# A change to a kernel

A Trainium2 kernel in Tile for eight cores. Each change is traced through the code before it is run; then its result is given, and at the end why.

## The inputs

From the reference program:

~~~python
kernel_name = 'mk_perceiver_d1_seqx_r2_e246e9'
~~~

The reference program's inputs, by name, type and shape, before any split over the cores:

~~~text
x: bfloat16 [8, 64, 512]
ctx_1024: bfloat16 [8, 1601, 512]
L0_xattn_Wq: bfloat16 [512, 512]
L0_xattn_bq: bfloat16 [512]
L0_xattn_Wk: bfloat16 [512, 512]
L0_xattn_bk: bfloat16 [512]
L0_xattn_Wv: bfloat16 [512, 512]
L0_xattn_bv: bfloat16 [512]
L0_xattn_Wo: bfloat16 [512, 512]
L0_xattn_bo: bfloat16 [512]
L0_attn_Wk: bfloat16 [512, 64]
L0_attn_Wv: bfloat16 [512, 64]
L0_attn_Wq: bfloat16 [8, 512, 64]
L0_attn_Wp: bfloat16 [512, 512]
L0_attn_bp: bfloat16 [512]
L0_ffn_rW: bfloat16 [512, 8]
L0_ffn_rb: bfloat16 [8]
L0_ffn_W1: bfloat16 [8, 512, 2048]
L0_ffn_b1: bfloat16 [8, 2048]
L0_ffn_W2: bfloat16 [8, 2048, 512]
L0_ffn_b2: bfloat16 [8, 512]
L0_ffn_sW1: bfloat16 [2, 512, 2048]
L0_ffn_sb1: bfloat16 [2, 2048]
L0_ffn_sW2: bfloat16 [2, 2048, 512]
L0_ffn_sb2: bfloat16 [2, 512]
~~~

## The kernel

This version passes the check below.

~~~python
import concourse.bass as bass
from concourse import mybir
from concourse.masks import make_identity
F32 = mybir.dt.float32
BF = mybir.dt.bfloat16
ACT = mybir.ActivationFunctionType
ALU = mybir.AluOpType
AX = mybir.AxisListType
CORES = ("core_a", "core_b", "hbm")
PAIR4 = ("core_b", "hbm")
E = 512
NKV = 1601
NT = 13
NEG = -1.0e30
EPS = 1e-5
CAP = 256
NB = CAP // 128
CUT = 256
PARTS = (slice(0, CUT), slice(CUT, E))
WIDTH = (CUT, E - CUT)
def input_shard_spec():
    return {
        "x": (CORES, None, None),
        "ctx_1024": (CORES, None, None),
        "L0_ffn_W1": (CORES, None, None),
        "L0_ffn_b1": (CORES, None),
        "L0_ffn_W2": (CORES, None, None),
        "L0_ffn_b2": (CORES, None),
        "L0_ffn_sW1": ("core_a", None, PAIR4),
        "L0_ffn_sb1": ("core_a", PAIR4),
        "L0_ffn_sW2": ("core_a", PAIR4, None),
    }
def kv_rows(i):
    return 128 if i < 12 else 65
def kernel(tc, ins, outs):
    nc = tc.nc
    out = outs[0]
    g = ins
    pid = nc.vector.partition_id()
    nc.scalar.preload_act_table_set("natural_log_exp_and_others")
    with (
        tc.sbuf_pool(name="const", bufs=1) as cp,
        tc.sbuf_pool(name="wts", bufs=1) as wp,
    ):
        ident = cp.tile([128, 128], BF, name="ident")
        make_identity(nc, ident[:])
        ones = cp.tile([1, 128], BF, name="ones")
        nc.gpsimd.memset(ones[:], 1.0)
        eps = cp.tile([64, 1], F32, name="eps")
        nc.gpsimd.memset(eps[:], EPS)
        x_sb = cp.tile([65, E], BF, name="x_sb")
        id1 = cp.tile([65, 64], BF, name="id1")
        nc.gpsimd.tensor_copy(id1[0:64, :], ident[0:64, 0:64])
        nc.gpsimd.memset(id1[64:65, :], 1.0)
        ctxT = wp.tile([128, 4, NT * 128], BF, name="ctxT")
        def load_T(t, name, lo=0, hi=E):
            nc.sync.dma_start_transpose(t[:, :, lo:hi], g[name][lo:hi, :])
        def load_ctx(lo, hi):
            nc.sync.dma_start_transpose(ctxT[:, :, lo:hi], g["ctx_1024"][0, lo:hi, :])
        nc.sync.dma_start(out=x_sb[0:64, :], in_=g["x"][0, :, :])
        wkT, wqT, wvT, woT = (wp.tile([128, 4, E], BF, name="T_" + n) for n in ("wk", "wq", "wv", "wo"))
        load_T(wkT, "L0_xattn_Wk", 0, 256)
        load_ctx(0, 256)
        load_T(wqT, "L0_xattn_Wq", 0, 256)
        load_T(wkT, "L0_xattn_Wk", 256, 512)
        load_T(wqT, "L0_xattn_Wq", 256, 512)
        load_ctx(256, 512)
        load_ctx(512, 1024)
        load_T(wvT, "L0_xattn_Wv")
        load_ctx(1024, 1536)
        load_ctx(1536, NKV - 1)
        nc.sync.dma_start(
            out=ctxT[:, :, NKV - 1], in_=g["ctx_1024"][0, NKV - 1, :].rearrange("(o p) -> p o", p=128)
        )
        load_T(woT, "L0_xattn_Wo")
        def bcast(name, ap, n):
            t = cp.tile([n, E], BF, name=name)
            nc.gpsimd.dma_start(out=t[:], in_=ap.partition_broadcast(n))
            return t
        def row(name, ap, eng=nc.sync):
            t = cp.tile([1, E], BF, name=name)
            eng.dma_start(out=t[:], in_=ap)
            return t
        def cols(name, ap, n, eng=nc.sync):
            t = cp.tile([128, n], BF, name=name)
            eng.dma_start(out=t[:], in_=ap.rearrange("(o p) -> p o", p=128))
            f = cp.tile([128, n], F32, name=name + "f")
            nc.gpsimd.tensor_copy(f[:], t[:])
            return f
        bq = row("bq", g["L0_xattn_bq"][:][None, :], nc.gpsimd)
        bk = cols("bk", g["L0_xattn_bk"][:], 4, nc.gpsimd)
        bv = cols("bv", g["L0_xattn_bv"][:], 4)
        bvb = cp.tile([128, 4, 64], BF, name="bvb")
        nc.gpsimd.tensor_copy(bvb[:], bv[:, :, None].broadcast_to([128, 4, 64]))
        nc.sync.dma_start(out=x_sb[64:65, :], in_=g["L0_xattn_bo"][:][None, :])
        bp = row("bp", g["L0_attn_bp"][:][None, :])
        b1 = cols("b1", g["L0_ffn_b1"][0, :], 16)
        sb1 = cols("sb1", g["L0_ffn_sb1"][0, :], 4)
        b2 = cp.tile([128, E], BF, name="b2")
        nc.sync.dma_start(out=b2[:], in_=g["L0_ffn_b2"][0, :].partition_broadcast(128))
        sb2 = cp.tile([2, E], BF, name="sb2")
        nc.sync.dma_start(out=sb2[:], in_=g["L0_ffn_sb2"][:, :])
        halves = cp.tile([2, 64], BF, name="halves")
        nc.gpsimd.memset(halves[:], 0.5)
        rb = cp.tile([128, 8], BF, name="rb")
        nc.sync.dma_start(out=rb[:], in_=g["L0_ffn_rb"][:].partition_broadcast(128))
        awk = wp.tile([128, 4, 2, 64], BF, name="awk")
        for h2 in range(2):
            nc.sync.dma_start(out=awk[:, :, h2, :], in_=g["L0_attn_Wk"][:, :].rearrange("(k p) d -> p k d", p=128))
        awv = wp.tile([128, 4, 64], BF, name="awv")
        nc.sync.dma_start(out=awv[:], in_=g["L0_attn_Wv"][:, :].rearrange("(k p) d -> p k d", p=128))
        awq = wp.tile([128, 4, 8, 64], BF, name="awq")
        for k in range(4):
            nc.sync.dma_start(
                out=awq[:, k, :, :],
                in_=g["L0_attn_Wq"][:, k * 128 : (k + 1) * 128, :].rearrange("h p d -> p h d"),
            )
        awp = wp.tile([128, 4, E], BF, name="awp")
        nc.sync.dma_start(out=awp[:], in_=g["L0_attn_Wp"][:, :].rearrange("(k p) d -> p k d", p=128))
        rw = wp.tile([128, 4, 8], BF, name="rw")
        nc.sync.dma_start(out=rw[:], in_=g["L0_ffn_rW"][:, :].rearrange("(k p) d -> p k d", p=128))
        sw1 = wp.tile([128, 4, E], BF, name="sw1")
        nc.sync.dma_start(out=sw1[:], in_=g["L0_ffn_sW1"][0, :, :].rearrange("(k p) d -> p k d", p=128))
        sw2 = wp.tile([128, 4, E], BF, name="sw2")
        nc.sync.dma_start(out=sw2[:], in_=g["L0_ffn_sW2"][0, :, :].rearrange("(k p) d -> p k d", p=128))
        w1 = wp.tile([128, 4, 2048], BF, name="w1")
        for k in range(4):
            nc.sync.dma_start(out=w1[:, k, :], in_=g["L0_ffn_W1"][0, k * 128 : (k + 1) * 128, :])
        w2 = wp.tile([128, 16, E], BF, name="w2")
        for k in range(0, 16, 4):
            nc.sync.dma_start(
                out=w2[:, k : k + 4, :],
                in_=g["L0_ffn_W2"][0, k * 128 : (k + 4) * 128, :].rearrange("(k p) d -> p k d", p=128),
            )
        mine = [cp.tile([128, 2, 64], BF, name=f"mine{i}") for i in range(2)]
        every = [cp.tile([128, 8, 2, 64], BF, name=f"every{i}") for i in range(2)]
        x2b = cp.tile([64, E], BF, name="x2b")
        V, A, T = nc.vector, nc.scalar, nc.tensor
        def layernorm(pool, src, tag):
            st = pool.tile([64, 2, 6], F32, name="st_" + tag)
            mv = pool.tile([64, 2], F32, name="mv_" + tag)
            for hf in range(2):
                V.bn_stats(out=st[:, hf, :], in_=src[hf][:])
            V.bn_aggr(out=mv[:], in_=st[:])
            rs = pool.tile([64, 1], F32, name="rs_" + tag)
            lv = pool.tile([64, 1], F32, name="lv_" + tag)
            A.activation(lv[:], mv[:, 1:2], ACT.Ln, bias=eps[:])
            A.activation(rs[:], lv[:], ACT.Exp, scale=-0.5)
            nm = pool.tile([64, 1], F32, name="nm_" + tag)
            V.scalar_tensor_tensor(nm[:], mv[:, 0:1], -1.0, rs[:], op0=ALU.mult, op1=ALU.mult)
            ya = pool.tile([64, 256], BF, name="ya_" + tag)
            yb = pool.tile([64, 256], BF, name="yb_" + tag)
            A.activation(yb[:], src[1][:], ACT.Identity, bias=nm[:], scale=rs[:])
            V.tensor_scalar(ya[:], src[0][:], mv[:, 0:1], rs[:], op0=ALU.subtract, op1=ALU.mult)
            return ya, yb
        with (
            tc.sbuf_pool(name="xa", bufs=1) as xp,
            tc.sbuf_pool(name="xs", bufs=3) as sp,
            tc.psum_pool(name="pmm", bufs=2) as pm,
            tc.manual_schedule(
                engines={mybir.EngineType.PE, mybir.EngineType.Activation, mybir.EngineType.DVE}
            ),
        ):
            def fill(w, m, n, tag="sc"):
                if n == 0:
                    return
                junk = pm.tile([128, 512], F32, name="junk", tag=tag, bufs=5 if tag == "sc" else 2)
                for _ in range(n):
                    T.matmul(
                        junk[0 : w.shape[1], 0 : m.shape[1]], w, m, start=True, stop=True, skip_group_check=True
                    )
            def copy(eng, dst, src):
                if eng is A:
                    A.copy(dst, src)
                else:
                    V.tensor_copy(dst, src)
            zero = xp.tile([128, 512], BF, name="zero")
            V.memset(zero[:], 0.0)
            vv = xp.tile([128, NT, 16, 34], BF, name="v")
            V.memset(vv[:, :, :, 32:34], 1.0)
            qbd = xp.tile([128, 4, 4, 64], BF, name="qbd")
            V.memset(qbd[:], 0.0)
            kT = xp.tile([128, 4, NT * 128], BF, name="kT")
            def k_job(lo, w, o, eng, tag="mm"):
                p = pm.tile([128, 512], F32, name="mm_k", tag=tag, bufs=5 if tag == "sc" else 2)
                for k in range(4):
                    T.matmul(
                        p[:, 0:w],
                        wkT[:, k, o * 128 : (o + 1) * 128],
                        ctxT[:, k, lo : lo + w],
                        start=k == 0,
                        stop=k == 3,
                    )
                def evac():
                    if eng is A:
                        A.activation(kT[:, o, lo : lo + w], p[:, 0:w], ACT.Identity, bias=bk[:, o : o + 1])
                    else:
                        V.tensor_scalar(kT[:, o, lo : lo + w], p[:, 0:w], bk[:, o : o + 1], None, op0=ALU.add)
                return eng, evac
            def k_last():
                lo, w = 1536, NKV - 1536
                p = pm.tile([128, 4, w], F32, name="mm_kl", tag="mm")
                for o in range(4):
                    for k in range(4):
                        T.matmul(
                            p[:, o, :],
                            wkT[:, k, o * 128 : (o + 1) * 128],
                            ctxT[:, k, lo : lo + w],
                            start=k == 0,
                            stop=k == 3,
                        )
                return V, lambda: V.tensor_tensor(
                    kT[:, :, lo : lo + w], p[:], bk[:, :, None].broadcast_to([128, 4, w]), op=ALU.add
                )
            def v_job(i, eng):
                r = kv_rows(i)
                p = pm.tile([128, 512], F32, name="mm_v", tag="mm")
                for k in range(4):
                    T.matmul(
                        p[0:r, :],
                        ctxT[:, k, i * 128 : i * 128 + r],
                        wvT[:, k, :],
                        start=k == 0,
                        stop=k == 3,
                    )
                return eng, lambda: copy(
                    eng, vv[0:r, i, :, 0:32], p[0:r, :].rearrange("p (a d) -> p a d", d=32)
                )
            fill(zero[:, 0:128], zero[:], 9)
            xa0, xb0 = layernorm(xp, [x_sb[0:64, 0:256], x_sb[0:64, 256:512]], "0")
            pq_ = [pm.tile([128, 2, 64], F32, name=f"mm_q{i}", tag="sc", bufs=5) for i in range(2)]
            for o in range(4):
                T.matmul(
                    pq_[o // 2][:, o % 2, :],
                    bq[:, o * 128 : (o + 1) * 128],
                    ones[:, 0:64],
                    start=o % 2 == 0,
                    stop=False,
                    skip_group_check=True,
                )
            k_job(0, 256, 0, A)[1]()
            xT = xp.tile([128, 4, 64], BF, name="xT")
            p = pm.tile([128, 4, 64], BF, name="mm_x", tag="sc", bufs=5)
            for c in range(4):
                T.transpose(p[:, c, :], (xa0, xb0)[c // 2][:, (c % 2) * 128 : (c % 2) * 128 + 128], ident[0:64, 0:64])
            V.tensor_copy(xT[:], p[:])
            k_job(0, 256, 1, V)[1]()
            def q_part(f, eng):
                for o in range(2):
                    for k in range(4):
                        T.matmul(
                            pq_[f][:, o, :],
                            wqT[:, k, 256 * f + o * 128 : 256 * f + (o + 1) * 128],
                            xT[:, k, :],
                            start=False,
                            stop=o == 1 and k == 3,
                            skip_group_check=True,
                        )
                return eng, lambda: q_evac(f)
            def q_evac(f):
                for j in range(4):
                    sl = slice(32 * j, 32 * j + 32)
                    A.activation(qbd[sl, 2 * f : 2 * f + 2, j, :], pq_[f][sl], ACT.Copy, scale=32.0**-0.5)
            q_part(0, A)[1]()
            fill(zero[:, 0:128], zero[:], 1)
            av = pm.tile([128, 8, 33], F32, name="av", tag="av", bufs=1)
            U = 2 * NT
            stiles = {}
            psc = {}
            rtiles = {}
            def unit(u):
                return (u % 2, u // 2) if u < 4 else (u // 2, u % 2)
            def unit_of(i, hf):
                return 2 * hf + i if i < 2 else 2 * i + hf
            def sc(u):
                i, hf = unit(u)
                r = kv_rows(i)
                pp = pm.tile([128, 512], F32, name="sc", tag="sc", bufs=5)
                for gg in range(2):
                    gi = hf * 2 + gg
                    T.matmul(
                        pp[0:r, gg * 256 : gg * 256 + 256],
                        kT[:, gi, i * 128 : i * 128 + r],
                        qbd[:, gi, :, :],
                        start=True,
                        stop=True,
                    )
                psc[u] = pp
            ttiles = {}
            ltiles = {}
            def relu_neg(u):
                r = kv_rows(unit(u)[0])
                t = sp.tile([128, 512], BF, name="t")
                V.tensor_scalar(t[0:r], psc[u][0:r], -1.0, 0.0, op0=ALU.mult, op1=ALU.max)
                ttiles[u] = t
            def log1p(u):
                r = kv_rows(unit(u)[0])
                ln = sp.tile([128, 512], F32, name="ln")
                A.activation(ln[0:r], ttiles[u][0:r], ACT.Ln, bias=1.0)
                ltiles[u] = ln
            def recip(u):
                r = kv_rows(unit(u)[0])
                rr = sp.tile([128, 512], BF, name="rr")
                A.activation(rr[0:r], ltiles[u][0:r], ACT.Exp, scale=-1.0)
                rtiles[u] = rr
            def post(u):
                r = kv_rows(unit(u)[0])
                s = sp.tile([128, 512], BF, name="s", bufs=20)
                V.scalar_tensor_tensor(s[0:r], psc[u][0:r], 1.0, rtiles[u][0:r], op0=ALU.add, op1=ALU.max)
                stiles[u] = s
            def attend(i):
                r = kv_rows(i)
                for a in range(16):
                    h2 = 64 * (a % 8 // 4)
                    T.matmul(
                        av[h2 : h2 + 64, a // 8 * 4 + a % 4, :],
                        stiles[unit_of(i, a // 8)][0:r, (a % 8) * 64 : (a % 8) * 64 + 64],
                        vv[0:r, i, a, 0:33],
                        start=(i == 0 and a in (0, 4)),
                        stop=(i == NT - 1 and a >= 8 and a % 4 == 3),
                        skip_group_check=True,
                    )
            mask = cp.tile([128, 4, 64], BF, name="mask")
            nc.gpsimd.memset(mask[:], 0.0)
            for h2 in range(2):
                nc.gpsimd.affine_select(
                    out=mask[64 * h2 : 64 * h2 + 64],
                    in_=mask[64 * h2 : 64 * h2 + 64],
                    compare_op=ALU.is_ge,
                    fill=NEG,
                    base=0,
                    pattern=[[0, 4], [-1, 64]],
                    channel_multiplier=1,
                )
            q2 = xp.tile([128, 4, 2, 64], BF, name="q2")
            nc.gpsimd.memset(q2[:], 0.0)
            k2 = xp.tile([128, 64], BF, name="k2")
            iota = cp.tile([128, CAP], BF, name="iota")
            nc.gpsimd.iota(
                iota[:], pattern=[[1, CAP]], base=0, channel_multiplier=0, allow_small_or_imprecise_dtypes=True
            )
            onesq = cp.tile([128, 128], BF, name="onesq")
            nc.gpsimd.memset(onesq[:], 1.0)
            tri = cp.tile([128, 128], BF, name="tri")
            nc.gpsimd.affine_select(
                out=tri[:],
                in_=onesq[:],
                compare_op=ALU.is_ge,
                fill=0.0,
                base=-1,
                pattern=[[1, 128]],
                channel_multiplier=-1,
            )
            fold = cp.tile([128, 4, 64], BF, name="fold")
            nc.gpsimd.memset(fold[:], 0.0)
            for j in range(4):
                for r in range(8):
                    nc.gpsimd.affine_select(
                        out=fold[:, j, 16 * j : 16 * j + 16],
                        in_=fold[:, j, 16 * j : 16 * j + 16],
                        compare_op=ALU.not_equal,
                        fill=1.0,
                        base=-16 * r,
                        pattern=[[-1, 16]],
                        channel_multiplier=1,
                    )
            sw2h = cp.tile([128, 4, E], BF, name="sw2h")
            nc.gpsimd.tensor_scalar(sw2h[:], sw2[:], 0.5, None, op0=ALU.mult)
            xacc = []
            def acc(w, m, start=False, halves=(0, 1)):
                for hf in halves:
                    T.matmul(
                        xacc[hf][:],
                        w,
                        m[:, 256 * hf : 256 * hf + 256],
                        start=start,
                        stop=False,
                        skip_group_check=True,
                    )
            def start_residual():
                for hf in range(2):
                    xacc.append(pm.tile([64, 256], F32, name=f"xacc{hf}", tag="mm"))
                acc(id1[:], x_sb, start=True)
                for c in range(4):
                    acc(bvb[:, c, :], woT[:, c, :])
            jobs = []
            def add_k(lo, w, *os):
                for o in os:
                    jobs.append((1.05, "K", lambda o=o: k_job(lo, w, o, V if o == 2 else A)))
            def add_v(*idx):
                for i in idx:
                    jobs.append((1.05, i, lambda i=i: v_job(i, V if i % 3 == 1 or i == 12 else A)))
            add_k(512, 512, 0, 1, 2, 3)
            add_v(0, 1)
            add_k(1024, 512, 0, 1, 2, 3)
            add_v(2, 3, 4, 5)
            jobs.append((0.55, "K", k_last))
            add_v(6, 7, 8, 9, 10, 11, 12)
            sc(0)
            relu_neg(0)
            sc(1)
            k_job(0, 256, 2, V)[1]()
            log1p(0)
            q_part(1, A)[1]()
            kl = k_job(0, 256, 3, V)
            relu_neg(1)
            kl[1]()
            recip(0)
            sc(2)
            sc(3)
            pend = [("K", *k_job(256, 256, o, (V, A)[o])) for o in range(2)]
            STEP = sum(j[0] for j in jobs) / (U - 1)
            done = 0.0
            ready = set()
            nav = 0
            for u in range(U + 1):
                if u + 1 < U:
                    log1p(u + 1)
                old, pend = pend, []
                if u + 1 == U - 1:
                    recip(u + 1)
                for _, eng, e in old:
                    if eng is A:
                        e()
                if u + 1 < U - 1:
                    recip(u + 1)
                if u >= 1:
                    post(u - 1)
                if u + 2 < U:
                    relu_neg(u + 2)
                for name, eng, e in old:
                    if eng is V:
                        e()
                    ready.add(name)
                if 1 <= u < U - 3:
                    sc(u + 3)
                if u == 0:
                    pend = [("K", *k_job(256, 256, o, (V, A)[o - 2])) for o in (2, 3)]
                elif jobs and done < (u + 1) * STEP:
                    cost, name, f = jobs.pop(0)
                    done += cost
                    pend.append((name, *f()))
                elif u == U - 1:
                    start_residual()
                last = min(nav + 2, NT - 2) if nav < NT - 1 else NT - 1
                if all(i in ready for i in range(nav, last + 1)) and 2 * last + 2 <= u:
                    for i in range(nav, last + 1):
                        attend(i)
                    nav = last + 1
            assert not jobs and not pend and nav == NT
            fill(woT[:, 0, 0:128], woT[:, 0, :], 2)
            rden = xp.tile([128, 8], F32, name="rden")
            V.reciprocal(rden[:], av[:, :, 32])
            cn = xp.tile([128, 8, 32], BF, name="cn")
            V.tensor_tensor(cn[:], av[:, :, 0:32], rden[:, :, None].broadcast_to([128, 8, 32]), op=ALU.mult)
            cT = xp.tile([128, 2, 128], BF, name="cT")
            p = pm.tile([128, 2, 128], BF, name="mm_ct", tag="sc", bufs=5)
            for hf in range(2):
                T.transpose(p[:, hf, :], cn[:, 4 * hf : 4 * hf + 4, :].rearrange("p a d -> p (a d)"), ident[:])
            V.tensor_copy(cT[:], p[:])
            fill(woT[:, 0, 0:128], woT[:, 0, :], 1)
            for hf in range(2):
                for c in range(4):
                    acc(cT[:, c // 2, (c % 2) * 64 : (c % 2) * 64 + 64], woT[:, c, :], halves=(hf,))
            fill(woT[:, 0, 0:128], woT[:, 0, :], 7)
            ya, yb = layernorm(xp, xacc, "1")
            yT = xp.tile([128, 4, 64], BF, name="yT")
            p = pm.tile([128, 4, 64], BF, name="p_yt", tag="sc", bufs=5)
            for c in range(4):
                T.transpose(p[:, c, :], (ya, yb)[c // 2][:, (c % 2) * 128 : (c % 2) * 128 + 128], ident[0:64, 0:64])
            V.tensor_copy(yT[:], p[:])
            pk = pm.tile([128, 64], F32, name="pk", tag="sc", bufs=5)
            pv = pm.tile([64, 64], F32, name="pv", tag="sc", bufs=5)
            pq = [pm.tile([128, 2, 64], F32, name=f"pq{i}", tag="sc", bufs=5) for i in range(2)]
            pS = pm.tile([128, 4, 64], F32, name="pS", tag="av", bufs=1)
            T.matmul(
                pS[:].rearrange("p a d -> p (a d)"),
                ident[:],
                mask[:].rearrange("p a d -> p (a d)"),
                start=True,
                stop=False,
                skip_group_check=True,
            )
            for a in range(4):
                for k in range(4):
                    T.matmul(
                        pq[a // 2][:, a % 2, :],
                        awq[:, k, 2 * a : 2 * a + 2, :].rearrange("p h d -> p (h d)"),
                        yT[:, k, :],
                        start=k == 0,
                        stop=k == 3,
                    )
            for k in range(4):
                T.matmul(
                    pk[:], awk[:, k].rearrange("p h d -> p (h d)"), yT[:, k, :], start=k == 0, stop=k == 3
                )
            for h2 in range(2):
                sl = slice(64 * h2, 64 * h2 + 64)
                V.tensor_scalar(q2[sl, 0:2, h2, :], pq[0][sl], 512.0**-0.5, None, op0=ALU.mult)
                A.activation(q2[sl, 2:4, h2, :], pq[1][sl], ACT.Copy, scale=512.0**-0.5)
            V.tensor_copy(k2[:], pk[:])
            for k in range(4):
                T.matmul(pv[:], yT[:, k, :], awv[:, k, :], start=k == 0, stop=k == 3)
            v_sb = xp.tile([64, 64], BF, name="v_sb")
            A.copy(v_sb[:], pv[:])
            for a in range(4):
                T.matmul(
                    pS[:, a, :],
                    q2[:, a].rearrange("p h t -> p (h t)"),
                    k2[:],
                    start=False,
                    stop=True,
                    skip_group_check=True,
                )
            acc(ones[:, 0:64], bp)
            fill(woT[:, 0, 0:128], woT[:, 0, :], 5)
            nmx = xp.tile([128, 4], F32, name="nmx")
            V.tensor_reduce(nmx[:], pS[:], axis=AX.X, op=ALU.max, negate=True)
            ex = [xp.tile([128, 2, 64], F32, name=f"ex{i}") for i in range(2)]
            sme = [xp.tile([128, 2], F32, name=f"sme{i}") for i in range(2)]
            rse = [xp.tile([128, 2], F32, name=f"rse{i}") for i in range(2)]
            pb = [xp.tile([128, 2, 64], BF, name=f"pb{i}") for i in range(2)]
            pT = [pm.tile([64, 2, 128], BF, name=f"pT{i}", tag="sc", bufs=5) for i in range(2)]
            pT_sb = [xp.tile([64, 2, 2, 64], BF, name=f"pT_sb{i}") for i in range(2)]
            po = [pm.tile([128, 2, 64], F32, name=f"po{i}", tag="sc", bufs=5) for i in range(2)]
            o_sb = [xp.tile([128, 2, 64], BF, name=f"o_sb{i}") for i in range(2)]
            for i in range(2):
                for a in range(2):
                    A.activation(
                        ex[i][:, a, :],
                        pS[:, 2 * i + a, :],
                        ACT.Exp,
                        bias=nmx[:, 2 * i + a : 2 * i + a + 1],
                        accum_out=sme[i][:, a : a + 1],
                    )
                V.reciprocal(rse[i][:], sme[i][:])
                V.tensor_tensor(pb[i][:], ex[i][:], rse[i][:, :, None].broadcast_to([128, 2, 64]), op=ALU.mult)
                for a in range(2):
                    T.transpose(pT[i][:, a, :], pb[i][:, a, :], ident[:])
            for i in range(2):
                copy((A, V)[i], pT_sb[i][:].rearrange("p a b d -> p (a b d)"), pT[i][:].rearrange("p a d -> p (a d)"))
                for h2 in range(2):
                    T.matmul(
                        po[i][64 * h2 : 64 * h2 + 64, :, :],
                        v_sb[:],
                        pT_sb[i][:, :, h2, :],
                        start=True,
                        stop=True,
                    )
                copy((A, V)[i], o_sb[i][:], po[i][:])
            for a in range(2):
                acc(o_sb[0][:, a, :], awp[:, a, :])
            for hf in range(2):
                for a in range(2):
                    acc(o_sb[1][:, a, :], awp[:, 2 + a, :], halves=(hf,))
            fill(woT[:, 0, 0:128], woT[:, 0, :], 7)
            za, zb = layernorm(xp, xacc, "2")
            for i in range(2):
                p = pm.tile([128, 2, 64], BF, name="p_zt", tag="sc", bufs=5)
                for c in range(2):
                    T.transpose(p[:, c, :], (za, zb)[i][:, c * 128 : c * 128 + 128], ident[0:64, 0:64])
                copy((V, A)[i], mine[i][:], p[:])
            acc(halves[:], sb2)
            fill(woT[:, 0, 0:128], woT[:, 0, :], 3)
            for hf in range(2):
                A.copy(x2b[:, 256 * hf : 256 * hf + 256], xacc[hf][:])
            nc.scalar.preload_act_table_set("gelu_and_others")
        with tc.collective(replica_groups=[list(range(8))], shared_outs=[t[:] for t in every], sems=2) as cc:
            ns = [
                cc.remote_dma_broadcast_einops(
                    every[i][:], mine[i][:], remote_sem=cc.sems[i], repeat="R p k t -> S p R k t"
                )
                for i in range(2)
            ]
            for i in range(2):
                cc.wait_inc(cc.sems[i], ns[i], acquire=[every[i][:]])
        with (
            tc.sbuf_pool(name="fo", bufs=1) as fp,
            tc.sbuf_pool(name="fa", bufs=1) as xp,
            tc.psum_pool(name="pf", bufs=3) as pm,
            tc.psum_pool(name="pg", bufs=1) as pg,
        ):
            part = [fp.tile([128, 4, WIDTH[i]], BF, name=f"part{i}") for i in range(2)]
            got = [fp.tile([128, 4, WIDTH[i]], BF, name=f"got{i}") for i in range(2)]
            fin = [fp.tile([64, WIDTH[i]], BF, name=f"fin{i}") for i in range(2)]
            allf = [fp.tile([64, 8, WIDTH[i]], BF, name=f"allf{i}") for i in range(2)]
            coll = tc.collective(
                replica_groups=[list(range(8))],
                shared_outs=[t[:] for t in got + allf],
                sems=4,
            )
            cc = coll.__enter__()
            sched = tc.manual_schedule(
                engines={mybir.EngineType.PE, mybir.EngineType.Activation, mybir.EngineType.DVE}
            )
            sched.__enter__()
            xc = xp.tile([128, 4, 4, 128], BF, name="xc")
            for i in range(2):
                for j in range(4):
                    V.tensor_copy(
                        xc[:, j, 2 * i : 2 * i + 2].rearrange("p k (r t) -> p r k t", t=16),
                        every[i][:, :, :, 16 * j : 16 * j + 16],
                    )
            hs = xp.tile([128, 4, 4, 8, 16], BF, name="hs")
            ph = {}
            def shared_mm(o, ks):
                if o not in ph:
                    ph[o] = pm.tile([128, 512], F32, name="p_h", tag="h")
                for k in ks:
                    T.matmul(
                        ph[o][:].rearrange("p (r t) -> p r t", t=64),
                        sw1[:, k, o * 128 : (o + 1) * 128],
                        every[k // 2][:, :, k % 2, :],
                        start=k == 0,
                        stop=k == 3,
                    )
            def shared_act(o):
                A.activation(
                    hs[:, o].rearrange("p j r a -> p r j a"),
                    ph[o][:].rearrange("p (r j a) -> p r j a", j=4, a=16),
                    ACT.Gelu,
                    bias=sb1[:, o : o + 1],
                )
            def shared_in(o):
                shared_mm(o, (2, 3) if o in ph else (0, 1, 2, 3))
                shared_act(o)
            for o in range(2):
                shared_mm(o, (0, 1))
            shared_in(0)
            pgt = pg.tile([128, 4, 8], F32, name="pgt", tag="g")
            for j in range(4):
                for k in range(4):
                    T.matmul(pgt[:, j, :], xc[:, j, k, :], rw[:, k, :], start=k == 0, stop=k == 3)
            gt = xp.tile([128, 4, 8], F32, name="gt")
            V.tensor_tensor(gt[:], pgt[:], rb[:, None, :].broadcast_to([128, 4, 8]), op=ALU.add)
            m8 = xp.tile([128, 4, 8], F32, name="m8")
            for j in range(4):
                V.max(m8[:, j, :], gt[:, j, :])
            ge = xp.tile([128, 4], F32, name="ge")
            V.tensor_copy(ge[:, :, None], gt[:, :, bass.ds(pid, 1)])
            sel = xp.tile([128, 4], F32, name="sel")
            V.tensor_tensor(sel[:], ge[:], m8[:, :, 1], op=ALU.is_ge)
            selb = xp.tile([128, 5], BF, name="selb")
            V.memset(selb[:, 4:5], 0.0)
            V.tensor_copy(selb[:, 0:4], sel[:])
            off = xp.tile([128, 4], F32, name="off")
            V.tensor_scalar(off[:], sel[:], -4096.0, 4096.0, op0=ALU.mult, op1=ALU.add)
            shared_in(1)
            zn = xp.tile([128, 4, E], BF, name="zn")
            def tokens(j):
                p = pm.tile([128, E], BF, name="p_zn", tag="h")
                for k in range(4):
                    T.transpose(p[:, k * 128 : (k + 1) * 128], xc[:, j, k, :], ident[:])
                if j % 2:
                    A.copy(zn[:, j, :], p[:])
                else:
                    V.tensor_copy(zn[:, j, :], p[:])
            shared_in(2)
            tokens(0)
            shared_in(3)
            tokens(1)
            prk = pg.tile([128, 5], F32, name="prk", tag="g")
            T.matmul(prk[:], tri[:], selb[:], start=True, stop=False, skip_group_check=True)
            for j in range(4):
                T.matmul(
                    prk[:, j + 1 : 5],
                    onesq[:],
                    selb[:, j : j + 1].broadcast_to([128, 4 - j]),
                    start=False,
                    stop=j == 3,
                    skip_group_check=True,
                )
            tokens(2)
            tokens(3)
            rank = xp.tile([128, 4], F32, name="rank")
            V.tensor_tensor(rank[:], prk[:, 0:4], off[:], op=ALU.add)
            cnt = xp.tile([1, 1], mybir.dt.int32, name="cnt")
            V.tensor_copy(cnt[:], prk[0:1, 4:5])
            P = xp.tile([128, 4, CAP], BF, name="P")
            def onehot(dst, rk):
                for j in range(4):
                    V.tensor_scalar(dst[:, j, :], iota[:], rk[:, j : j + 1], None, op0=ALU.is_equal)
            onehot(P, rank)
            msum = xp.tile([128, 4], F32, name="msum")
            V.tensor_tensor(msum[:], m8[:, :, 0], m8[:, :, 1], op=ALU.add)
            dlt = xp.tile([128, 4], F32, name="dlt")
            V.scalar_tensor_tensor(dlt[:], ge[:], 2.0, msum[:], op0=ALU.mult, op1=ALU.subtract)
            th = xp.tile([128, 4], F32, name="th")
            A.activation(th[:], dlt[:], ACT.Tanh, scale=0.5)
            V.tensor_scalar(th[:], th[:], 0.5, 0.5, op0=ALU.mult, op1=ALU.add)
            wtb = xp.tile([128, 4], BF, name="wtb")
            V.tensor_tensor(wtb[:], th[:], sel[:], op=ALU.mult)
            psh = [pg.tile([128, E], F32, name=f"psh{j}") for j in range(4)]
            def shared_out(j):
                for o in range(4):
                    T.matmul(
                        psh[j][:],
                        hs[:, o, j].rearrange("p r a -> p (r a)"),
                        sw2h[:, o, :],
                        start=o == 0,
                        stop=False,
                        skip_group_check=True,
                    )
            xg = xp.tile([128, 4, CAP], BF, name="xg")
            h = xp.tile([128, 16, CAP], BF, name="h")
            PT = xp.tile([128, NB, 4, 128], BF, name="PT")
            ys = xp.tile([128, NB, E], BF, name="ys")
            wsl = xp.tile([128, NB], F32, name="wsl")
            b2w = xp.tile([128, NB, E], F32, name="b2w")
            def gather(sel_):
                for kk in range(2):
                    p = pm.tile([128, 2, CAP], F32, name="p_g", tag="h")
                    for k2 in range(2):
                        k = kk * 2 + k2
                        for j in range(4):
                            T.matmul(
                                p[:, k2, :],
                                zn[:, j, k * 128 : (k + 1) * 128],
                                sel_[:, j, :],
                                start=j == 0,
                                stop=j == 3,
                            )
                    if kk:
                        A.copy(xg[:, 2:4, :], p[:])
                    else:
                        V.tensor_copy(xg[:, 0:2, :], p[:])
            def hidden(sel_):
                p = pm.tile([128, NB, 4, 128], BF, name="p_pt", tag="h")
                for b in range(NB):
                    for j in range(4):
                        T.transpose(p[:, b, j, :], sel_[:, j, b * 128 : (b + 1) * 128], ident[:])
                V.tensor_copy(PT[:], p[:])
                pw = pg.tile([128, NB], F32, name="pw", tag="g")
                for b in range(NB):
                    for j in range(4):
                        T.matmul(
                            pw[:, b : b + 1],
                            sel_[:, j, b * 128 : (b + 1) * 128],
                            wtb[:, j : j + 1],
                            start=j == 0,
                            stop=j == 3,
                        )
                V.tensor_copy(wsl[:], pw[:])
                for b in range(NB):
                    V.tensor_scalar(b2w[:, b, :], b2[:], wsl[:, b : b + 1], None, op0=ALU.mult)
                for oo in range(8):
                    p = pm.tile([128, 2, CAP], F32, name="p_e", tag="h")
                    for o2 in range(2):
                        o = oo * 2 + o2
                        for k in range(4):
                            T.matmul(
                                p[:, o2, :],
                                w1[:, k, o * 128 : (o + 1) * 128],
                                xg[:, k, :],
                                start=k == 0,
                                stop=k == 3,
                            )
                    for o2 in range(2):
                        o = oo * 2 + o2
                        A.activation(h[:, o, :], p[:, o2, :], ACT.Gelu, bias=b1[:, o : o + 1])
            def slots(f, b, between=None):
                cs = PARTS[f]
                p = pm.tile([128, WIDTH[f]], F32, name="p_y", tag="h")
                for o in range(16):
                    T.matmul(p[:], h[:, o, b * 128 : (b + 1) * 128], w2[:, o, cs], start=o == 0, stop=o == 15)
                    if o == 5 and between is not None:
                        between()
                V.scalar_tensor_tensor(
                    ys[:, b, cs], p[:], wsl[:, b : b + 1], b2w[:, b, cs], op0=ALU.mult, op1=ALU.add
                )
            def scatter(f, b, last):
                cs = PARTS[f]
                for j in range(4):
                    T.matmul(
                        psh[j][:, cs],
                        PT[:, b, j, :],
                        ys[:, b, cs],
                        start=False,
                        stop=last,
                        skip_group_check=True,
                    )
            for j in range(4):
                shared_out(j)
            sched.__exit__(None, None, None)
            count = nc.values_load(
                cnt[0:1, 0:1],
                engines=(mybir.EngineType.PE, mybir.EngineType.Activation, mybir.EngineType.DVE),
                skip_runtime_bounds_check_because="a sum of 512 zeros and ones, used only in a comparison",
            )
            with tc.If(count > CAP):
                rank2 = xp.tile([128, 4], F32, name="rank2")
                V.tensor_scalar(rank2[:], rank[:], -float(CAP), None, op0=ALU.add)
                P2 = xp.tile([128, 4, CAP], BF, name="P2")
                onehot(P2, rank2)
                gather(P2)
                hidden(P2)
                for f in range(2):
                    for b in range(NB):
                        slots(f, b)
                        scatter(f, b, False)
            sends = []
            ms = []
            def send(f):
                cs = PARTS[f]
                for j in range(4):
                    if j % 2:
                        A.copy(part[f][:, j, :], psh[j][:, cs])
                    else:
                        V.tensor_copy(part[f][:, j, :], psh[j][:, cs])
                sends.append(
                    cc.remote_dma_broadcast_einops(
                        got[f][:],
                        part[f][:],
                        remote_sem=cc.sems[f],
                        rearrange="R (S a) j f -> S (R a) j f",
                    )
                )
            pf = []
            def residual(f):
                pf.append(pm.tile([64, WIDTH[f]], F32, name="p_f", tag="h"))
                T.matmul(pf[f][:], ident[0:64, 0:64], x2b[:, PARTS[f]], start=True, stop=False)
            def finish(f):
                cc.wait_inc(cc.sems[f], sends[f], acquire=[got[f][:]])
                for j in range(4):
                    T.matmul(pf[f][:], fold[:, j, :], got[f][:, j, :], start=False, stop=j == 3)
                if f:
                    A.copy(fin[f][:], pf[f][:])
                else:
                    V.tensor_copy(fin[f][:], pf[f][:])
                ms.append(
                    cc.remote_dma_broadcast_einops(
                        allf[f][:], fin[f][:], remote_sem=cc.sems[2 + f], repeat="R t f -> S t R f"
                    )
                )
            with tc.manual_schedule(
                engines={mybir.EngineType.PE, mybir.EngineType.Activation, mybir.EngineType.DVE}
            ):
                junk = pg.tile([128, E], F32, name="junk2", tag="g")
                gather(P)
                hidden(P)
                slots(0, 0)
                slots(0, 1)
                slots(1, 0, lambda: (scatter(0, 0, False), scatter(0, 1, True), send(0)))
                slots(1, 1)
                scatter(1, 0, False)
                scatter(1, 1, True)
                send(1)
                residual(0)
                residual(1)
                finish(0)
                for _ in range(2):
                    T.matmul(junk[:], ident[:], sw2h[:, 0, :], start=True, stop=True, skip_group_check=True)
                finish(1)
                for i in range(2):
                    cc.wait_inc(cc.sems[2 + i], ms[i], acquire=[allf[i][:]])
            coll.__exit__(None, None, None)
            for i in range(2):
                nc.sync.dma_start(
                    out=out[:, :, PARTS[i]].rearrange("r t f -> t r f"),
                    in_=allf[i][:],
                )
~~~

## The check

Each version is built for the chip and then run in the instruction-level simulator with its race detector on. The run must end, and the outputs must be finite and agree with the reference within bounds. A version can fail by a data race, a semaphore race, a deadlock, NaN or inf, wrong values, a read of memory that it has not written, or a refusal by the build. The simulator fills memory that was never written with NaN and refuses most reads of bytes that still belong to an earlier tile. Tile gives a tile its slot at its first write; tiles of one tag take their slots in the order in which the code first writes them, while other ready work may be reordered; a deadlock over slots is found when the kernel is built. The race detector takes semaphore waits and drains, with what follows from them, as order. Queue order serves between TensorE's matmuls and transposes, except in the row-tile case below; on another engine it does not order a compute instruction's write after an earlier compute instruction's read, whatever the distance. It also counts as data races, when nothing orders them, two engines on one PSUM bank and 32-partition quadrant, reads included; two matmuls from different row tiles of one tiling mode into one bank and quadrant; and two Pool instructions in which different Q7 cores both read or both write the same 16 partitions, the cores being counted from each operand's start partition. A wait on an engine's compute instruction covers its earlier compute instructions. Most reads of SBUF or PSUM bytes last written under another tensor's name are refused, padding included.

## Change 1, to the kernel above

~~~diff
--- before.py
+++ after.py
@@ -178,8 +178,7 @@
             V.memset(zero[:], 0.0)
             vv = xp.tile([128, NT, 16, 34], BF, name="v")
             V.memset(vv[:, :, :, 32:34], 1.0)
-            qbd = xp.tile([128, 4, 4, 64], BF, name="qbd")
-            V.memset(qbd[:], 0.0)
+            qT = xp.tile([128, 4, 64], BF, name="qT")
             kT = xp.tile([128, 4, NT * 128], BF, name="kT")
             def k_job(lo, w, o, eng, tag="mm"):
                 p = pm.tile([128, 512], F32, name="mm_k", tag=tag, bufs=5 if tag == "sc" else 2)
@@ -258,9 +257,7 @@
                         )
                 return eng, lambda: q_evac(f)
             def q_evac(f):
-                for j in range(4):
-                    sl = slice(32 * j, 32 * j + 32)
-                    A.activation(qbd[sl, 2 * f : 2 * f + 2, j, :], pq_[f][sl], ACT.Copy, scale=32.0**-0.5)
+                A.activation(qT[:, 2 * f : 2 * f + 2, :], pq_[f][:], ACT.Copy, scale=32.0**-0.5)
             q_part(0, A)[1]()
             fill(zero[:, 0:128], zero[:], 1)
             av = pm.tile([128, 8, 33], F32, name="av", tag="av", bufs=1)
@@ -278,13 +275,14 @@
                 pp = pm.tile([128, 512], F32, name="sc", tag="sc", bufs=5)
                 for gg in range(2):
                     gi = hf * 2 + gg
-                    T.matmul(
-                        pp[0:r, gg * 256 : gg * 256 + 256],
-                        kT[:, gi, i * 128 : i * 128 + r],
-                        qbd[:, gi, :, :],
-                        start=True,
-                        stop=True,
-                    )
+                    for j in range(4):
+                        T.matmul(
+                            pp[0:r, gg * 256 + j * 64 : gg * 256 + j * 64 + 64],
+                            kT[32 * j : 32 * j + 32, gi, i * 128 : i * 128 + r],
+                            qT[32 * j : 32 * j + 32, gi, :],
+                            start=True,
+                            stop=True,
+                        )
                 psc[u] = pp
             ttiles = {}
             ltiles = {}
~~~

### Trace

1. Hunks in order.
 - Hunk 1 drops the SBUF tile `qbd` [128,4,4,64] BF and its `V.memset(qbd[:], 0.0)`; it adds `qT` [128,4,64] BF in pool `xa`.
 - Hunk 2 replaces four ScalarE evacuations per half, each 32 partitions high, by one `A.activation(qT[:, 2 * f : 2 * f + 2, :], pq_[f][:], ...)`.
 - Hunk 3 replaces each 128-row matmul of `sc(u)`, 256 columns wide, by four matmuls over 32 partitions, each writing 64 columns of `pp` (tag "sc", five slots). No semaphore, tag or slot count changes.

2. Hunk 1, space and leftover names. `qbd` took 4*4*64*2 = 2048 bytes per partition; `qT` takes 4*64*2 = 512. Space shrinks. The only readers of `qbd` were `sc`, and its only writers were the memset and `q_evac`; the diff edits all three, so no stale name stays behind. The removed memset ran on VectorE ahead of the ScalarE writes, and the order it imposed concerned only `qbd` bytes.

3. Hunk 2, shapes. `pq_[f]` is [128,2,64] F32 in one bank, 512 bytes. The output `qT[:, 2f:2f+2, :]` is [128,2,64] BF in SBUF. Input and output both begin at partition 0. ScalarE may read PSUM and write SBUF, and the scale is an immediate as before. For f=0 it writes gi 0 and 1; for f=1, gi 2 and 3. All 128 partitions are written, with no padding that needs zeros.

4. Is `qT` written before each read? `q_part(0, A)[1]()` is issued before `sc(0)`. `unit(0)` gives (0,0) and `unit(1)` gives (1,0), so `sc(0)` and `sc(1)` read gi 0 and 1. `q_part(1, A)[1]()` comes next, then `sc(2)` with unit (0,1) and `sc(3)` with (1,1), reading gi 2 and 3. From u=4 on, both halves exist. Each read has an earlier writer under the same name, and Tile derives the ScalarE to TensorE wait from it.

5. Is `kT` ready for the sliced reads? `sc(0)` needs `kT[:, 0:2, 0:128]`; `k_job(0, 256, 0, A)` and `k_job(0, 256, 1, V)` precede it. `sc(2)` needs gi 2 and 3, filled by `k_job(0, 256, 2, V)` and by `kl`, evacuated at `kl[1]()`. Slicing partitions 32j..32j+31 only narrows those reads, so this place holds.

6. Hunk 3, arithmetic. In the old form, block j of `qbd` held q only on partitions 32j..32j+31 and zero elsewhere, so columns j*64..j*64+63 equalled the sum over those 32 partitions. The new form takes exactly that sum. The column offset `gg * 256 + j * 64` runs over 0, 64, 128, 192 for gg=0 and 256, 320, 384, 448 for gg=1; 448+64 = 512 covers the tile. The value meant is unchanged.

7. Operand legality. For j=0..3 the stationary operand `kT[32 * j : 32 * j + 32, gi, ...]` and the moving operand `qT[32 * j : 32 * j + 32, gi, :]` both start at 0, 32, 64 and 96. The Trainium skill's TensorE page lists those as the row positions of a tile, fixed by where both operands start in SBUF. Output is 64 fp32 columns from PSUM partition 0. Nothing there calls for a refusal.

8. Do the `start=True` flags harm neighbours? Each start clears the written bits of the whole bank over the touched quadrants, not the data. Every one of the eight matmuls is a single-member group with `stop=True`; none adds to an earlier result, so the clearing of bits loses nothing. For i=12, r=65 and the matmul writes partitions 0..64; the readers use `0:r`.

9. Where do the four matmuls write together? `pp` is [128,512] F32: 512*4 = 2048 bytes per partition, exactly one bank. Run `sc(0)`, gg=0: j=0 uses array rows 0-31 and writes columns 0..63, partitions 0..127; j=1 uses rows 32-63 and writes columns 64..127, same partitions; j=2 uses rows 64-95; j=3 uses rows 96-127. All four hit the same bank in all four quadrants, from four different row tiles of the 32-row mode.

10. Do disjoint columns help? The collision is counted per bank and 32-partition quadrant, not per address. The Trainium skill's PSUM page says that different row tiles are not able to access the same PSUM bank at the same time, that software must synchronise them, and that two such writes into one bank and quadrant raised error 1004 at four or more fp32 columns per matmul. Here each matmul has 64 columns.

11. Does anything order j=0 before j=1? Both are TensorE instructions, so the queue is the only candidate. The check states that queue order serves between TensorE's matmuls and transposes, "except in the row-tile case below". The TensorE page describes matmuls of different row groups running concurrently, starting about 4 ns apart. Tile serialises accesses of two different engines to one bank, but leaves two TensorE instructions to queue order. Between the inner-loop iterations there is no instruction on another engine, no drain and no wait whose semaphore the preceding matmul raises: the first matmul of the unit takes any waits for `kT`, `qT` and the slot, and the rest follow directly. No line closes this.

12. Is it met on other trips? The step from gg=0, j=3 (rows 96-127) to gg=1, j=0 (rows 0-31) shares the bank too. Middle trip u=12: `unit(12)` = (6,0), r=128, the same pattern. Last, u=25: (12,1), r=65, quadrants 0 to 2. So all 26 units have it, beginning with `sc(0)`.

13. Did the old code have such a pair elsewhere? `acc(id1[:], ...)` has K=65, `acc(ones...)` K=1 and `acc(halves[:], sb2)` K=2, all starting at partition 0; `av` and `po` change only the output partition, which is the column tile. None places two row positions in one bank, so this exposure is new.

14. Remaining place: slot reuse of tag "sc". The order of first writes and the count of tiles per unit are as before, so no new slot cycle appears.

15. Weighing. Values, spaces, first writes and operand starts hold. The row-tile conflict in `sc(0)` sits in straight-line code on every schedule and comes ahead of any possible value error. The forecast is a data race reported on the PSUM bank of `pp`, between the j=0 and j=1 matmuls of the first `sc` unit.

Verdict before the run: it fails with a data race (chance of passing: 4 in 100).

### Result

The version failed with a data race.

~~~text
concourse.bass_interp.WorkerRaceCondition: Worker process crashed during simulation: 1 (exit code 1), 2 (exit code 1), 3 (exit code 1), 4 (exit code 1), 5 (exit code 1), 6 (exit code 1), 7 (exit code 1), 8 (exit code 1)
Worker 1 raised bass_rust.PsumBankConflict: PSUM bank conflict (core 0): PE WRITE(sc_394) and the earlier PE WRITE(sc_394) both use PSUM bank 0, partitions 0-31, and nothing orders them: the earlier instruction is PE instruction #70 and engine PE is only synchronized with PE instructions through #66. PSUM collision: two Tensor Engine matmuls from different row tiles (stationary operands at SBUF partitions 0 and 32, tiling mode 32x128) write the same PSUM bank quadrant (partitions 0-127 and 0-127) without ordering. The PE array runs different row tiles of one tiling mode concurrently; on trn2 t [cut]
Prior Instruction I-395 :  PE Matmult wait:S[Activation_88]>=5 out=[dt.float32@sc_394_set:[[512, 128], [1, 64]]] in=[dt.bfloat16@qT_213_set:[[256, 32], [1, 64]], dt.bfloat16@kT_214_set:[[6656, 32], [1, 128]]] start_tensor_calc=True stop_tensor_calc=True tile_size=(32, 128) tile_position=(0, 0) ldweights=False  layer=timed_kernel
Current Instruction I-396 :  PE Matmult out=[dt.float32@sc_394_set+64:[[512, 128], [1, 64]]] in=[dt.bfloat16@qT_213_set+8192:[[256, 32], [1, 64]], dt.bfloat16@kT_214_set+212992:[[6656, 32], [1, 128]]] start_tensor_calc=True stop_tensor_calc=True tile_size=(32, 128) tile_position=(32, 0) ldweights=False  layer=timed_kernel
Prior Instruction Traceback:
File "kernel.py", line 397, in kernel
sc(0)
File "kernel.py", line 279, in sc
T.matmul(
~~~

## Trying a fix

Steps 9 to 11 found this fault. I-395 and I-396 are the j=0 and j=1 matmuls of `sc(0)`, row tiles 0 and 32, both writing `sc_394` in PSUM bank 0. PE is synchronized only through #66, short of prior #70. Each row-tile change within a unit, where all matmuls write one bank, needs a completion wait or an explicit drain.

~~~diff
--- before.py
+++ after.py
@@ -274,7 +274,12 @@
                 r = kv_rows(i)
                 pp = pm.tile([128, 512], F32, name="sc", tag="sc", bufs=5)
-                for gg in range(2):
-                    gi = hf * 2 + gg
-                    for j in range(4):
+                for j in range(4):
+                    if j:
+                        V.tensor_copy(
+                            pp[0:r, j * 64 : j * 64 + 1],
+                            pp[0:r, 256 + (j - 1) * 64 : 256 + (j - 1) * 64 + 1],
+                        )
+                    for gg in range(2):
+                        gi = hf * 2 + gg
                         T.matmul(
                             pp[0:r, gg * 256 + j * 64 : gg * 256 + j * 64 + 64],
~~~

Each copy reads the last matmul of row tile j-1 and writes a column that the first matmul of row tile j overwrites. TensorE therefore waits for VectorE, which waited for TensorE, at all three changes of row tile. The final values stay, and no tile is added. New risk lies in 78 VectorE copies inside the manual order; every wait points backwards in program order, so a deadlock is unlikely. Slot reuse already follows the VectorE reads. Chance of passing: 86 in 100.

The patched version passed the check.

The run confirms that three copies per unit supply the wait between row tiles in all 26 units. It does not show that each copy is needed alone, and the patched version was not run on a chip. The patch cures the fault and keeps `qT` and the 32-row matmuls. It gives up the overlap of row tiles within a unit and ties `sc` to VectorE. No other place needs mending.

## Why change 1 failed

The rule stands in the Trainium skill's PSUM page: different row tiles of one tiling mode may not write one bank and quadrant without ordering. By the rules of the check, TensorE queue order does not supply that order across row tiles. Before the change, 128-row matmuls kept row tiles out of `sc`, and the zeros of `qbd` kept the heads apart. A chip would be harmed too: the same page reports measured error 1004 at four or more fp32 columns per matmul, and these have 64.

The trace in hindsight. The forecast was right, and steps 9 to 11 decided it.

One step is false in a detail. Step 11 says "the first matmul of the unit takes any waits for `kT`, `qT` and the slot, and the rest follow directly". In `sc(0)` the gg=0 matmuls read `kT` gi 0, evacuated on ScalarE; gi 1 is evacuated on VectorE by `k_job(0, 256, 1, V)`, so the first gg=1 matmul needs a wait of its own. That wait covers no earlier matmul of the unit and does not lie between j=0 and j=1, so the conclusion stands.

Open doubts settled: the operands built, and the conflict came at the first unit. The failing run stopped there; the patched version ran every unit and its values agreed with the reference, which bears out the arithmetic of step 6.

To carry over. When one full-height matmul is split into matmuls over slices of its operands' partitions, check whether pieces from different row tiles of one tiling mode write one PSUM bank and quadrant with no completion wait between them; disjoint columns and queue order do not separate them.
